# A change to a kernel

A Trainium2 kernel in raw Bass. Each change is traced through the code before it is run; then its result is given, and at the end why.

## The inputs

From the reference program:

~~~python
kernel_name = 'mk_metaformer_d1_conv_nchw256_r4_d8863b'
~~~

The reference program's inputs, by name, type and shape:

~~~text
x: float32 [16, 64, 56, 56]
L0_conv_weight: float32 [64, 64, 3, 3]
L0_conv_bias: float32 [64]
L0_ffn_W_gat: float32 [64, 16]
L0_ffn_att_src: float32 [4, 4]
L0_ffn_att_dst: float32 [4, 4]
L0_ffn_b_gat: float32 [16]
L0_ffn_ln_gamma: float32 [16]
L0_ffn_ln_beta: float32 [16]
L0_ffn_W1: float32 [4, 64, 128]
L0_ffn_b1: float32 [4, 128]
L0_ffn_W2: float32 [4, 128, 64]
L0_ffn_b2: float32 [4, 64]
L0_ffn_edge_index: int32 [2, 262144]
~~~

## The kernel

This version passes the check below. Parts that the changes do not touch are left out, as marked.

~~~python
from contextlib import ExitStack, contextmanager
import concourse.bass as bass
from concourse import mybir
F32 = mybir.dt.float32
BF16 = mybir.dt.bfloat16
F16 = mybir.dt.float16
I32 = mybir.dt.int32
U32 = mybir.dt.uint32
U16 = mybir.dt.uint16
ALU = mybir.AluOpType
ACT = mybir.ActivationFunctionType
AX = mybir.AxisListType
P = 128
B, CH, HGT, WID = 16, 64, 56, 56
HALF_ROWS = HGT // 2
HALF = HALF_ROWS * WID
CHUNKS = 4
CHUNK = HALF // CHUNKS
# ... lines 19 to 26 left out
PTOK = 98
# ... lines 28 to 37 left out
QUAD = P // CHUNKS
# ... lines 39 to 72 left out
UG = 8
# ... lines 74 to 76 left out
UNROLL = 4
MAX_UNITS = (EDGES + SG * NB * (RUN - 1) + NB * (U * P - RUN)) // (U * P)
NG = -(-MAX_UNITS // UG)
# ... lines 80 to 92 left out
EXPERTS, HID = 4, 128
# ... lines 94 to 98 left out
PAIR_Q = 2 * HGT * WID // P
PAIR_TURNS = PAIR_Q // GQ
assert PAIR_TURNS * GQ == PAIR_Q and PAIR_COUNT * PAIR_Q == NQ
class Signal:
    def __init__(self, sem):
        self.sem, self.base, self.k = sem, 0, 0
# ... lines 105 to 111 left out
def hold(eng, sem, value, turns):
    eng.wait_ge(sem, value)
    eng.sem_inc(turns, 1)
@contextmanager
def rolled(eng, start, stop, sig, per_trip):
    first = sig.value
    with eng.Fori(start, stop) as i:
        sig.base, sig.k = (i - start) * per_trip + first, 0
        yield i
        assert sig.k == per_trip, sig.k
    sig.base, sig.k = first + (stop - start) * per_trip, 0
def build(nc, x, conv_w, conv_b, w_gat, att_src, att_dst, b_gat, ln_g, ln_b, w1, b1, w2, b2, edges, out):
    ctx = ExitStack()
    with ctx:
        def sb(name, shape, dt=F32):
            return ctx.enter_context(nc.sbuf_tensor(name, shape, dt))
        def sems(names):
            return {n: ctx.enter_context(nc.semaphore(n)) for n in names.split()}
# ... lines 130 to 133 left out
        x1_d = dram("x1_d", [B * CHUNKS, P, CHUNK])
        t_d = dram("t_d", [B * CHUNKS, P, CHUNK])
        mlp_d = dram("mlp_d", [B * CHUNKS, P, EXPERTS, CHUNK])
# ... lines 137 to 163 left out
        b2s = sb("b2s", [P, EXPERTS])
# ... lines 165 to 168 left out
        A = ctx.enter_context(nc.psum_tensor("A", [P, 4, 512], F32))
        C = ctx.enter_context(nc.psum_tensor("C", [P, 4, 512], F32))
        with ExitStack() as ph:
            def tb(name, shape, dt=F32):
                return ph.enter_context(nc.sbuf_tensor(name, shape, dt))
# ... lines 174 to 245 left out
            sent = [ctx.enter_context(nc.semaphore(f"sent{k}")) for k in range(2)]
            block = ph.enter_context(nc.Block())
# ... lines 248 to 256 left out
            def _(sp):
# ... lines 258 to 266 left out
                for k, v in enumerate((b_gat, ln_g, ln_b)):
                    sp.dma_start(vecs[:, k, :], v.rearrange("(k f) -> k f", k=1).broadcast_to([P, FEAT])).then_inc(s["weights_loaded"], 16)
                for k, v in enumerate((att_src, att_dst)):
                    sp.dma_start(att[:, k, :], v.rearrange("(k h) d -> k (h d)", k=1).broadcast_to([P, FEAT])).then_inc(s["weights_loaded"], 16)
                sp.dma_start(b1s[:], b1.rearrange("e f -> f e"), allow_slow_non_contiguous=True).then_inc(s["weights_loaded"], 16)
                sp.dma_start(w2s[:], w2.rearrange("e f d -> f e d")).then_inc(s["weights_loaded"], 16)
                for k in range(2):
                    sp.dma_start(b2s[k * CH:(k + 1) * CH, :], b2.rearrange("e c -> c e"), allow_slow_non_contiguous=True).then_inc(s["weights_loaded"], 16)
# ... lines 275 to 279 left out
                def store_normed(i, k, more):
                    hold(sp, s["normed"], i * 2 * PARTS + (k + 1) * PARTS, s["sp_turns"])
# ... lines 282 to 298 left out
                def store_q(i, k, more):
                    hold(sp, s["quantised"], i * 2 + k + 1, s["sp_turns"])
# ... lines 301 to 318 left out
                def store_rows(b):
                    hold(sp, s["rows_ready"], b + 1, s["sp_turns"])
                    for h in range(2):
                        sp.dma_start(node_img[b, h], rows[:, :, h * ROW:(h + 1) * ROW]).then_inc(s["rows_stored"], 16)
                def store_pair(i, more):
                    for k in range(2):
                        b = i * 2 + k
                        hold(sp, s["summed"], b + 1, s["sp_turns"])
                        sp.dma_start(x1_d[bass.ds(b * CHUNKS, CHUNKS)].rearrange("c p n -> p c n"), X[k]).then_inc(s[f"x1_stored{k}"], 16)
                        if not (isinstance(b, int) and b == 0):
                            store_rows(b - 1)
                        hold(sp, s["tokens_ready"], b + 1, s["sp_turns"])
                        sp.dma_start(t_d[bass.ds(b * CHUNKS, CHUNKS)].rearrange("c p n -> p c n"), D[k]).then_inc(s[f"t_stored{k}"], 16)
                        if more:
                            hold(sp, s[f"x1_stored{k}"], i * 16 + 16, s["sp_turns"])
# ... lines 334 to 347 left out
            def _(pool):
# ... lines 349 to 353 left out
                link(pool, pool.affine_select(out=ident[:], in_=ident[:], compare_op=ALU.not_equal, fill=1.0, base=0,
# ... lines 355 to 358 left out
                for r in range(2):
                    link(pool, pool.affine_select(out=fold[:], in_=fold[:], compare_op=ALU.not_equal, fill=1.0, base=-r * CH,
# ... lines 361 to 363 left out
                link(pool, pool.affine_select(out=upto[:], in_=upto[:], compare_op=ALU.is_gt, fill=0.0, base=1,
                                              pattern=[[-1, P]], channel_multiplier=1), step)
                link(pool, pool.iota(scratch_i[:], pattern=[[1, P]], base=0, channel_multiplier=0), step)
                link(pool, pool.tensor_copy(lane[:], scratch_i[:]), step)
                link(pool, pool.iota(scratch_i[:, 0:ID_W], pattern=[[1, ID_W]], base=0, channel_multiplier=ID_W), step)
# ... lines 369 to 378 left out
                for c in range(CHUNKS):
                    for h in range(2):
                        link(pool, pool.affine_select(out=fan[:, h * CH:(h + 1) * CH], in_=fan[:, h * CH:(h + 1) * CH], compare_op=ALU.not_equal, fill=1.0,
                                                      base=-(c * QUAD + h), pattern=[[0, CH]], channel_multiplier=1), step)
# ... lines 383 to 390 left out
                link(pool, pool.iota(scratch_i[:, 0:RUN_COLS], pattern=[[P, RUN_COLS]], base=0, channel_multiplier=1), step)
                link(pool, pool.tensor_copy(run_no[:], scratch_i[:, 0:RUN_COLS]), step)
                link(pool, pool.tensor_copy(lane_h[:], lane[:].rearrange("p (l k) -> p l k", k=1).broadcast_to([P, P, LINE])), step)
                link(pool, pool.memset(pick[:], 0.0), step)
                for h in range(2):
                    mine = pick[:, :, h * CH:(h + 1) * CH]
                    for r in range(3):
                        link(pool, pool.affine_select(out=mine, in_=mine, compare_op=ALU.not_equal, fill=1.0, base=-(h * 3 + r) * EXPERTS,
# ... lines 399 to 404 left out
                with pool.Fori(0, SG // 2) as i:
                    for k in range(2):
                        hold(pool, s["group_slots"], i * 2 + k + 1, s["pool_turns"])
                        hold(pool, s["group_out"], i * 2 + k + 1, s["pool_turns"])
# ... lines 409 to 414 left out
            def part_of(u):
                b, part = u // PARTS, u % PARTS
                return b, b % 2, slice(part * PART_CHUNKS, (part + 1) * PART_CHUNKS), part
            def part_centred(pe, u):
# ... lines 419 to 422 left out
                for c in range(cs.start, cs.stop):
                    mm = pe.matmul(A[:, c, 0:CHUNK], centre[:], X[k][:, c, :], start=True, stop=True)
                mm.then_inc(s["mean_ready"], 1)
            def part_variance(pe, u):
# ... lines 427 to 429 left out
                for j in range(PTOK_TILES):
                    mm = pe.matmul(A[0:PTOK, cs.start, CHUNK + j * 2:CHUNK + (j + 1) * 2], squares[:, j * PTOK:(j + 1) * PTOK],
                                   halves[:].rearrange("p (h c) -> p h c", h=2)[:, :, 0], start=True, stop=True)
                mm.then_inc(s["var_ready"], 1)
            def part_spread(pe, u):
                b, k, cs, part = part_of(u)
                per = CHUNK // PTOK
                pe.wait_ge(s["rstd_ready"], u + 1)
                for j in range(PTOK_TILES):
                    for h in range(2):
                        mm = pe.matmul(A[h * CH:(h + 1) * CH, cs.start + j // per, (j % per) * PTOK:(j % per + 1) * PTOK],
                                       rstd1[:, part, j, h:h + 1].broadcast_to([PTOK, CH]), ident[0:PTOK, 0:PTOK], start=True, stop=True)
                mm.then_inc(s["rstd_spread"], 1)
            def rank_cols(q):
                return [slice((q % 2) * RANK_COLS + c * PSUM_COLS, (q % 2) * RANK_COLS + (c + 1) * PSUM_COLS) for c in range(RANK_COLS // PSUM_COLS)]
            def rank_step(pe, q):
# ... lines 446 to 451 left out
                for c, cols in enumerate(rank_cols(q)):
                    mm = pe.matmul(C[:, (q % 2) * 2 + c, :], twin_h[:, b:b + 1].broadcast_to([P, P]), base_h[:, cols], start=False, stop=True)
                mm.then_inc(s["rank_ready"], 1)
            def centred_of(pe, src_t, done):
                for c in range(CHUNKS):
                    mm = pe.matmul(A[:, c, 0:CHUNK], centre[:], src_t[:, c, :], start=True, stop=True)
# ... lines 458 to 465 left out
            def spread_rstd(pe, out_ps, done):
                for j in range(TOK_TILES):
                    for h in range(2):
                        mm = pe.matmul(out_ps[h * CH:(h + 1) * CH, j // 4, (j % 4) * TOK:(j % 4 + 1) * TOK],
                                       rstd[:, j, h:h + 1].broadcast_to([TOK, CH]), ident[0:TOK, 0:TOK], start=True, stop=True)
                mm.then_inc(done, 1)
            @block.tensor
            def _(pe):
# ... lines 474 to 483 left out
                for k in range(4):
                    mm = pe.matmul(A[:, k, 0:n], ones[0:TWIN, :], flat_count[0:TWIN, k * n:(k + 1) * n], start=True, stop=True)
# ... lines 486 to 491 left out
                def sort_step(g, k, j, part=None):
                    if part != 1:
                        if j == 0 and not (isinstance(g, int) and g < 2):
# ... lines 495 to 523 left out
                def convolve(i, k):
                    pe.wait_ge(s[f"c_loaded{k}"], i * 64 + 64)
                    for c in range(CHUNKS):
                        sums = A[:, c, 0:CHUNK].rearrange("p (r w) -> p r w", w=WID)
# ... lines 528 to 533 left out
                def project(b, k):
                    if not (isinstance(b, int) and b == 0):
# ... lines 536 to 541 left out
                def image_pair(i, last=False):
                    for k in range(2):
                        b, g = i * 2 + k, i * 2 + k + SG // 2 + 1
                        sorts = not (last and k == 1)
# ... lines 546 to 550 left out
                        for c in range(CHUNKS):
                            mm = pe.matmul(A[c * QUAD:(c + 1) * QUAD, 0, 0:CHUNK], thin[:], S[:, c, :], start=True, stop=True)
# ... lines 553 to 556 left out
                        for c in range(CHUNKS):
                            mm = pe.matmul(A[:, c, 0:CHUNK], fan[c * QUAD:(c + 1) * QUAD, :], std2[c * QUAD:(c + 1) * QUAD, :], start=True, stop=True)
# ... lines 559 to 572 left out
            def _(act):
# ... lines 574 to 576 left out
                def group_out(i, k):
                    act.wait_ge(s["step_sums"], i * 4 + k * 2 + 2)
                    if not (isinstance(i, int) and i == 0):
# ... lines 580 to 582 left out
                def deviations(eps, k, ready):
                    act.activation(dev[:].rearrange("p j h -> p (j h)"), C[0:TOK, k, VAR_AT:VAR_AT + 2 * TOK_TILES], ACT.Sqrt, bias=eps[0:TOK]).then_inc(ready, 1)
                def part_squares(u):
# ... lines 586 to 589 left out
                    act.copy(D[k][:, cs], A[:, cs, 0:CHUNK]).then_inc(s["centred"], 1)
                    act.activation(S[:, cs], A[:, cs, 0:CHUNK], ACT.Square).then_inc(s["squared"], 1)
                def part_deviations(u):
                    b, k, cs, part = part_of(u)
                    act.wait_ge(s["var_ready"], u + 1)
                    act.activation(dev1[:, part].rearrange("p j h -> p (j h)"), A[0:PTOK, cs.start, CHUNK:CHUNK + 2 * PTOK_TILES], ACT.Sqrt,
                                   bias=eps_c[0:PTOK]).then_inc(s["deviated"], 1)
# ... lines 597 to 607 left out
                def rows_out(b):
                    act.wait_ge(s["projected"], b + 1)
                    if not (isinstance(b, int) and b == 0):
                        act.wait_ge(s["rows_stored"], b * 32)
                    act.copy(rows[:].rearrange("p (k j) f -> p k (j f)", k=2), C[0:TOK, 2:4, 0:14 * ROW]).then_inc(s["rows_ready"], 1)
                def image_pair(i, last=False):
                    for k in range(2):
                        b = i * 2 + k
                        act.wait_ge(s["mean2_ready"], b + 1)
                        if not (isinstance(i, int) and i == 0):
                            act.wait_ge(s[f"t_stored{k}"], i * 16)
                        act.copy(D[k], A[:, :, 0:CHUNK]).then_inc(s["centred2"], 1)
                        act.activation(S[:], A[:, :, 0:CHUNK], ACT.Square).then_inc(s["squared2"], 1)
                        act.wait_ge(s["var2_ready"], b + 1)
                        act.activation(std2[:], A[:, 0, 0:CHUNK], ACT.Sqrt, bias=eps_t[:]).then_inc(s["deviated2"], 1)
                        if not (last and k == 1):
# ... lines 624 to 630 left out
            def _(dve):
# ... lines 632 to 654 left out
                dve.tensor_tensor(count[0:TWIN], fold[0:TWIN, 0:NB].rearrange("p (b k) -> p b k", k=1).broadcast_to([TWIN, NB, SG]),
                                  group_tot[0:TWIN].rearrange("p (k g) -> p k g", k=1).broadcast_to([TWIN, NB, SG]), ALU.mult).then_inc(s["counted"], 1)
# ... lines 657 to 665 left out
                L(dve.tensor_scalar(banks(runs_i), A[:, :, 0:n], float(RUN - 1), None, ALU.add))
# ... lines 667 to 677 left out
                L(dve.tensor_tensor(passed[:], end_b[:].rearrange("p (k n) -> p k n", k=1).broadcast_to([P, ID_W, NB]),
                                    unit_no[:].rearrange("p (n k) -> p n k", k=1).broadcast_to([P, ID_W, NB]), ALU.is_le))
# ... lines 680 to 683 left out
                L(dve.tensor_tensor(shift_g[:, :, 0:NB].rearrange("p g b -> p b g"), before,
                                    start_b[:].rearrange("p (b k) -> p b k", k=1).broadcast_to([P, NB, SG]), ALU.add))
# ... lines 686 to 695 left out
                L(dve.tensor_tensor(mine, local[:, :, 0:NB], fold[:, 0:NB].rearrange("p (k b) -> p k b", k=1).broadcast_to([P, SG, NB]), ALU.mult))
# ... lines 697 to 699 left out
                L(dve.scalar_tensor_tensor(out=base_i.rearrange("p (g t) -> p g t", g=SG),
                                           in0=group_base[:].rearrange("p (g k) -> p g k", k=1).broadcast_to([P, SG, SORT_TILES]),
# ... lines 702 to 710 left out
                def take(q):
# ... lines 712 to 718 left out
                    cols = slice(h * RANK_COLS, (h + 1) * RANK_COLS)
                    dve.copy_predicated(pos[:, cols], mask_h[:, b % 2, cols].bitcast(U16),
                                        C[:, h * 2:h * 2 + 2, :].rearrange("p k n -> p (k n)")).then_inc(s["ranks_taken"], 1)
                def one_hot_step(i, k, j, which=None):
                    g = i * 2 + k
                    if which != 1 and not (isinstance(g, int) and g == 0):
                        dve.wait_ge(s["step_sums"], g * 2 + j - 1)
                    cols = bass.ds((g * 2 + j) * STEP, STEP)
                    def over(v, n):
                        return v.rearrange("p (n k t) -> p n k t", k=1, t=LINE).broadcast_to([P, LINES, n, LINE])
                    def lanes(n):
                        return lane_h[:, 0:n, :].rearrange("p (k c) t -> p k c t", k=1).broadcast_to([P, LINES, n, LINE])
# ... lines 731 to 734 left out
                def spread_step(i, k, j):
                    for v in range(FIELDS):
                        dve.tensor_tensor(wide_rec[:, j, :, v], hot_col,
                                          rec[:, bass.ds(i * 4 + k * 2 + j, 1), v, :].rearrange("p k (n c t) -> p (k n) c t", c=1, t=LINE).broadcast_to([P, LINES, SLOT_COLS, LINE]),
                                          ALU.mult).then_inc(s["spread_steps"], 1)
                def group_places(i, k):
                    here = bass.ds(i * 2 + k, 1)
                    L(dve.tensor_tensor(reached[:], local[:, here, :].broadcast_to([P, RUN_COLS, BLKS]),
                                        run_no[:].rearrange("p (c k) -> p c k", k=1).broadcast_to([P, RUN_COLS, BLKS]), ALU.is_le))
                    L(dve.tensor_tensor(reached[:], reached[:], delta[:, here, :].broadcast_to([P, RUN_COLS, BLKS]), ALU.mult))
# ... lines 745 to 748 left out
                    if not (isinstance(i, int) and i == 0):
# ... lines 750 to 753 left out
                def quantise(vals, whole, quant, n):
                    def wide(v):
                        return v.rearrange("p (n k) -> p n k", k=1).broadcast_to([P, n, GROUP])
# ... lines 757 to 775 left out
                for h in range(2):
                    a = slice(h * CH, (h + 1) * CH)
# ... lines 778 to 789 left out
                def part_scale(u):
# ... lines 791 to 793 left out
                    dve.tensor_tensor(D[k][:, cs], D[k][:, cs], A[:, cs, 0:CHUNK], ALU.mult).then_inc(s["normed"], 1)
# ... lines 795 to 811 left out
                def quantise_chunk(i, k):
                    dve.wait_ge(s[f"f_loaded{k}"], i * 16 + 16)
                    if not (isinstance(i, int) and i == 0):
# ... lines 815 to 824 left out
                with rolled(dve, 1, QCHUNKS // 2, step, 2 * (9 + SORT_LINKS)) as i:
# ... lines 826 to 828 left out
                def image_pair(i, last=False):
                    for k in range(2):
                        b, at = i * 2 + k, (i + SG // 4 + k, 1 - k)
                        sorts = not (last and k == 1)
# ... lines 833 to 835 left out
                        dve.scalar_tensor_tensor(out=X[k], in0=A[:, :, 0:CHUNK], scalar=cbias[:], in1=X[k],
# ... lines 837 to 848 left out
                        dve.tensor_tensor(D[k], D[k], A[:, :, 0:CHUNK], ALU.mult).then_inc(s["tokens_ready"], 1)
# ... lines 850 to 852 left out
                with rolled(dve, 1, B // 2 - 1, step, 2 * SORT_LINKS) as i:
                    image_pair(i)
                image_pair(B // 2 - 1, True)
        late = ctx.enter_context(ExitStack())
        acc = late.enter_context(nc.sbuf_tensor("acc", [P, NQ, VALS], F32))
        na = late.enter_context(nc.sbuf_tensor("na", [P, NQ, HEADS], F32))
        nb = late.enter_context(nc.sbuf_tensor("nb", [P, NQ, HEADS], F32))
        with ExitStack() as ph:
            def tb(name, shape, dt=F32):
                return ph.enter_context(nc.sbuf_tensor(name, shape, dt))
# ... lines 863 to 873 left out
            lo_hot = tb("lo_hot", [P, UNROLL, G, P])
            hi_hot = tb("hi_hot", [P, UNROLL, G, HI])
            lo_hot_t = tb("lo_hot_t", [P, G, P])
            dst_rows = tb("dst_rows", [P, 2, UG, HI, HEADS])
            gath = tb("gath", [P, BUFS, G, ROW])
            picked = tb("picked", [P, G, HEADS, HI])
# ... lines 880 to 893 stand in the diff
            vals = V[:, 0:G * VALS].rearrange("p (t v) -> p t v", t=G)
            dst_damp = V[:, G * VALS:G * (VALS + HEADS)].rearrange("p (t f) -> p t f", t=G)
            lane_v = V[:, G * (VALS + HEADS):G * (VALS + HEADS) + P]
            assert G * (VALS + HEADS) + P <= 512
            def over_nodes(v, n):
                return v.rearrange("p (k f) -> p k f", k=1).broadcast_to([P, NQ, n])
            def bank_of(u):
                return 1 + u // 2 % 2, u % 2 * HI * VALS
            def unit_blocks(eng, g):
                return nc.values_load_multi_w_load_instructions(
                    blk_row[0:1, bass.ds(g * UG, UG)], engines=[eng.engine], min_val=0, max_val=NQ - HI,
                    skip_runtime_bounds_check_because="the blocks are clamped to the last one where they are made")[1]
            MLP_CHUNKS = B * CHUNKS
            MLP_TRIPS = MLP_CHUNKS * 2 // UNROLL
            TRIPS = (NG - 3) // UNROLL
            LAST = NG - TRIPS * UNROLL
            assert LAST_UNITS % 2 == 0 and MLP_TRIPS <= TRIPS and UG % 4 == 0 and LAST >= 3
# ... lines 911 to 913 left out
            def _(sp):
# ... lines 915 to 918 left out
                    n = NQ // 4
                    sp.dma_start(nodes[:, k * n:(k + 1) * n, :], node_d.rearrange("(q l) f -> l q f", l=P)[:, k * n:(k + 1) * n, :]).then_inc(s["nodes_loaded"], 16)
                sp.wait_ge(s["factors_ready"], 2)
                for k in range(4):
                    n = NQ // 4
# ... lines 924 to 933 stand in the diff
                for g in range(NG):
                    if g == BUFS:
                        pool.wait_ge(s["table_stored"], 64)
                    if g >= BUFS:
                        pool.wait_ge(s["rows_used"], g - BUFS + 1)
# ... lines 939 to 943 left out
            def _(act):
# ... lines 945 to 949 left out
                def raw_factors(g):
                    act.wait_ge(s["gaps_ready"], 1)
                    act.wait_ge(gathered[g], G * 16)
                    for h in range(HEADS):
                        act.activation(gath[:, g, :, FEAT + HEADS + h], gath[:, g, :, FEAT + h], ACT.Exp, bias=fast_gap[:, h:h + 1]).then_inc(s["raw_fast"], 1)
                    act.wait_ge(s["raw_fast"], (g + 1) * HEADS)
                    for h in range(HEADS):
                        act.activation(gath[:, g, :, FEAT + h], gath[:, g, :, FEAT + h], ACT.Exp, bias=slow_gap[:, h:h + 1], scale=0.2).then_inc(s["raw_ready"], 1)
                def turned_copy(g, half):
                    act.wait_ge(s["turned"], g * 2 + half + 1)
                    if not (isinstance(g, int) and g == 0):
                        act.wait_ge(s["picked_ready"], g * 2 - 1 + half)
                    for c in range(2):
                        t = half * G // 2 + c * 4
                        act.copy(lo_hot_t[:, t:t + 4, :].rearrange("p t e -> p (t e)"), A[:, c, :]).then_inc(s["turned_copied"], 1)
                def gelu(m, h, e):
# ... lines 966 to 982 stand in the diff
                        act.sem_inc(s["act_turns2"], 1)
                    qs = unit_blocks(act, g)
                    for v in range(UG):
                        act.copy(dst_rows[:, k % 2, v], damp[:, bass.ds(qs[v], HI), :]).then_inc(s["dst_rows_ready"], 1)
# ... lines 987 to 1011 stand in the diff
                    stage_dst(k, k)
                for g in range(2):
                    for half in range(2):
                        turned_copy(g, half)
# ... lines 1016 to 1018 left out
                for k in range(UNROLL):
                    body(0, k, True)
                    if k + 2 < BUFS:
                        raw_factors(k + 2)
# ... lines 1023 to 1035 stand in the diff
                pe.transpose(C[0:HEADS, 1, 0:P], amax[:], ident[:]).then_inc(s["amax_turned"], 1)
                pe.wait_ge(s["amax_diag"], 1)
                pe.matmul(A[:, 3, 0:HEADS], ones[0:HEADS, :], amax_d[:], start=True, stop=True).then_inc(s["amax_spread"], 1)
                def turn(g, k, half):
                    if half == 0:
                        pe.wait_ge(s["lo_hot_ready"], g + 1)
                    if not (isinstance(g, int) and g == 0 and half == 0):
                        pe.wait_ge(s["turned_copied"], g * 4 + half * 2)
                    for j in range(G // 2):
                        mm = pe.transpose(A[:, j // 4, (j % 4) * P:(j % 4 + 1) * P], lo_hot[:, k, half * G // 2 + j, :], ident[:])
                    mm.then_inc(s["turned"], 1)
                def pick_dst(g, k, half):
                    pe.wait_ge(s["turned_copied"], g * 4 + half * 2 + 2)
                    if half == 0 and not (isinstance(g, int) and g == 0):
                        pe.wait_ge(s["picked_read"], g)
                    pe.wait_ge(s["dst_rows_ready"], g * UG + (half + 1) * UG // 2)
# ... lines 1052 to 1055 left out
                def scatter(g, k, pairs):
                    if pairs[0] == 0:
                        pe.wait_ge(s["spread_ready"], g + 1)
                    for w in pairs:
                        if isinstance(g, int) and g == NG - 1 and 2 * w >= LAST_UNITS:
                            break
                        if w >= 2 or not (isinstance(g, int) and g == 0):
                            pe.wait_ge(s["pair_added"], g * PAIRS + w - 1)
                        for u in range(2 * w, 2 * w + 2):
                            bank, at = bank_of(u)
                            for j in range(U):
                                mm = pe.matmul(C[:, bank, at:at + HI * VALS], lo_hot[:, k % UNROLL, u * U + j, :],
                                               spread[:, u * U + j].rearrange("p h v -> p (h v)"), start=(j == 0), stop=(j == U - 1))
                        mm.then_inc(s["scattered"], 1)
                def up(m, h, e):
                    a = slice(h * CH, (h + 1) * CH)
                    if e == 0:
                        pe.wait_ge(s[f"t_loaded{h}"], m * 16 + 16)
                    pe.matmul(A[:, 2, 0:CHUNK], w1s[a, e, :], T[a, :], start=True, stop=True).then_inc(s["hidden"], 1)
                    if e == EXPERTS - 1:
                        pe.wait_ge(s["hidden"], (m * 2 + h) * EXPERTS + EXPERTS)
                        pe.sem_inc(s[f"t_used{h}"], 1)
                def down(m, h, e):
                    v = (m * 2 + h) * EXPERTS + e
                    pe.wait_ge(s["gelu_ready"], v + 1)
                    if not (isinstance(m, int) and m == 0 and h == 0 and e == 0):
                        pe.wait_ge(s["expert_out"], v)
                    pe.matmul(A[h * CH:(h + 1) * CH, 3, 0:CHUNK], w2s[:, e, :], hid[:], start=True, stop=True).then_inc(s["expert_done"], 1)
                def body(i, k, with_mlp, last=False):
                    g, k2 = i * UNROLL + k, (k + 2) % UNROLL
                    m, h = i * (UNROLL // 2) + k // 2, k % 2
                    turns = not last or k + 2 < LAST
                    def mlp_step(e):
                        if with_mlp:
                            if e:
                                down(m, h, e - 1)
                            if e < EXPERTS:
                                up(m, h, e)
                    mlp_step(0)
                    scatter(g, k, range(0, PAIRS // 2))
                    mlp_step(1)
                    if turns:
                        turn(g + 2, k2, 0)
                    mlp_step(2)
                    scatter(g, k, range(PAIRS // 2, PAIRS))
                    mlp_step(3)
                    if turns:
                        turn(g + 2, k2, 1)
                        pick_dst(g + 2, k2, 0)
                    mlp_step(4)
                    if turns:
                        pick_dst(g + 2, k2, 1)
# ... lines 1108 to 1113 left out
                for k in range(UNROLL):
                    body(0, k, True)
                with pe.Fori(1, MLP_TRIPS) as i:
                    for k in range(UNROLL):
                        body(i, k, True)
                with pe.Fori(MLP_TRIPS, TRIPS) as i:
                    for k in range(UNROLL):
                        body(i, k, False)
                for k in range(LAST):
                    body(TRIPS, k, False, True)
            @block.vector
            def _(dve):
# ... lines 1126 to 1132 left out
                def field(v, dt):
                    for h in range(PARTS_U):
                        a = slice(h * RUN_ROWS, (h + 1) * RUN_ROWS)
# ... lines 1136 to 1150 left out
                def one_hots(g, k):
                    L(dve.tensor_tensor(hi_hot[:, k], lane_v[:, 1:HI + 1].rearrange("p (k h) -> p k h", k=1).broadcast_to([P, G, HI]),
                                        hi[:, bass.ds(g * G, G)].rearrange("p (t k) -> p t k", k=1).broadcast_to([P, G, HI]), ALU.is_equal))
                    dve.tensor_tensor(lo_hot[:, k], lane_v.rearrange("p (k h) -> p k h", k=1).broadcast_to([P, G, P]),
                                      lo[:, bass.ds(g * G, G)].rearrange("p (t k) -> p t k", k=1).broadcast_to([P, G, P]),
# ... lines 1156 to 1165 left out
                L(dve.tensor_copy(amax[:], A[:, 3, 0:HEADS]))
# ... lines 1167 to 1177 left out
                for h in range(HEADS):
                    L(dve.tensor_tensor(acc[:, :, h * DIM:(h + 1) * DIM], nodes[:, :, h * DIM:(h + 1) * DIM],
                                        nb[:, :, h:h + 1].broadcast_to([P, NQ, DIM]), ALU.mult))
                def pick_damp(g, k):
                    dve.wait_ge(s["picked_ready"], g * 2 + 2)
                    dve.tensor_tensor(picked[:], C[:, 0, 0:G * HI * HEADS].rearrange("p (t h f) -> p t f h", t=G, h=HI),
                                      hi_hot[:, k].rearrange("p t (k h) -> p t k h", k=1).broadcast_to([P, G, HEADS, HI]),
# ... lines 1185 to 1187 left out
                def weigh(g, i, k):
                    weight = vals[:, :, FEAT:VALS]
                    if isinstance(g, int) and g < BUFS:
                        dve.wait_ge(s["raw_ready"], (g + 1) * HEADS)
                    elif isinstance(g, int) and g == NG - 1:
                        dve.wait_ge(gathered[g % BUFS], g // BUFS * (G * 16) + LAST_TILES * 16)
                    else:
                        dve.wait_ge(gathered[k % BUFS], (i * (UNROLL // BUFS) + k // BUFS + 1) * (G * 16))
                    L(dve.tensor_tensor(weight, gath[:, k % BUFS, :, FEAT:FEAT + HEADS], dst_damp, ALU.mult))
                    L(dve.tensor_tensor(weight, gath[:, k % BUFS, :, FEAT + HEADS:ROW], weight, ALU.max))
                    dve.tensor_tensor(vals[:, :, 0:FEAT].rearrange("p t (h d) -> p t h d", h=HEADS),
                                      gath[:, k % BUFS, :, 0:FEAT].rearrange("p t (h d) -> p t h d", h=HEADS),
                                      weight.rearrange("p t (h k) -> p t h k", k=1).broadcast_to([P, G, HEADS, DIM]),
                                      ALU.mult).then_inc(s["rows_used"], 1)
                def spread_out(g, k):
                    dve.wait_ge(s["rows_used"], g + 1)
                    dve.tensor_tensor(spread[:], hi_hot[:, k].rearrange("p t (h k) -> p t h k", k=1).broadcast_to([P, G, HI, VALS]),
                                      vals.rearrange("p t (k v) -> p t k v", k=1).broadcast_to([P, G, HI, VALS]),
                                      ALU.mult).then_inc(s["spread_ready"], 1)
                def add_up(g):
                    qs = unit_blocks(dve, g)
                    for u in range(LAST_UNITS if isinstance(g, int) and g == NG - 1 else UG):
                        bank, at = bank_of(u)
                        if u % 2 == 0:
                            dve.wait_ge(s["scattered"], g * PAIRS + u // 2 + 1)
                        here = acc[:, bass.ds(qs[u], HI), :]
# ... lines 1214 to 1224 stand in the diff
                    if left >= 1:
                        weigh(g + 1, i + (k + 1) // UNROLL, (k + 1) % UNROLL)
                        spread_out(g + 1, (k + 1) % UNROLL)
                pick_damp(0, 0)
# ... lines 1229 to 1270 stand in the diff
            @block.sync
            def _(sp):
# ... lines 1273 to 1291 stand in the diff
                    half = p % 2
                    rows = gate_d.rearrange("k q e l -> e (k q) l")
                    low, high = gate_t[0:3 * EXPERTS, half], gate_t[3 * EXPERTS:2 * 3 * EXPERTS, half].rearrange("e q l -> e (q l)")
                    q0, first = p * PAIR_Q, P - SHIFT_L
                    act.dma_start(low, rows[:, q0:q0 + PAIR_Q, :]).then_inc(s[f"gate_loaded{half}"], 16)
                    act.dma_start(high[:, 0:first], rows[:, q0 + SHIFT_Q, SHIFT_L:P]).then_inc(s[f"gate_loaded{half}"], 16)
                    act.dma_start(high[:, first:first + (PAIR_Q - SHIFT_Q - 1) * P].rearrange("e (q l) -> e q l", l=P),
# ... lines 1299 to 1304 left out
                act.activation(na[:, :, 1], na[:, :, 0], ACT.Sqrt, bias=eps_t[:], scale=1.0 / FEAT).then_inc(s["sqrt_ready"], 1)
# ... lines 1306 to 1315 left out
                def gates_in(p):
                    for i in range(p * PAIR_TURNS, (p + 1) * PAIR_TURNS):
                        act.wait_ge(*stored(i))
                    if p >= 2:
                        act.wait_ge(s["gate_ready"], (p - 1) * PER * 2)
# ... lines 1321 to 1329 left out
            def _(pe):
# ... lines 1331 to 1336 left out
                def spread_gates(p):
                    pe.wait_ge(s[f"gate_loaded{p % 2}"], (p // 2 + 1) * 48)
                    for n in range(p * PER, (p + 1) * PER):
                        at = (n % PER) // CHUNKS * HGT * WID + n % CHUNKS * CHUNK
                        for j in range(2):
                            w = n * 2 + j
                            if w >= 3:
                                pe.wait_ge(s["gated_ready"], w - 2)
                            for e in range(2):
                                mm = pe.matmul(sums_of[w % 3][:, e], pick[:, 2 * j + e, :], gate_t[:, p % 2].rearrange("e q l -> e (q l)")[:, at:at + CHUNK],
                                               start=True, stop=True)
                            mm.then_inc(s["gate_ready"], 1)
# ... lines 1349 to 1353 left out
                        turn_gates(p + EARLY)
            @block.gpsimd
            def _(pool):
                for e in range(EXPERTS):
                    pool.memset(rank[:, :, e], float(EXPERTS - 1 - e)).then_inc(s["ranks_begun"], 1)
# ... lines 1359 to 1373 stand in the diff
                def L(instr):
                    link(dve, instr, step)
                L(dve.tensor_reduce(beta[:], vecs[:, 2, :].rearrange("p (h d) -> p d h", h=HEADS), AX.X, ALU.add))
                def over(v, m):
                    return v.rearrange("p (k f) -> p k f", k=1).broadcast_to([P, NQ, m])
                def wide(v, m):
                    return v.broadcast_to([P, NQ, m])
# ... lines 1381 to 1385 left out
                L(dve.tensor_tensor(by_head, by_head, logit.rearrange("p q (h d) -> p q h d", d=1).broadcast_to([P, NQ, HEADS, DIM]), ALU.mult))
# ... lines 1387 to 1401 left out
                top, total = acc[:, :, 8:9], acc[:, :, 9]
# ... lines 1403 to 1405 left out
                dve.wait_ge(s["ranks_begun"], EXPERTS)
# ... lines 1407 to 1414 left out
                L(dve.tensor_reduce(total, logit, AX.X, ALU.add))
                L(dve.reciprocal(acc[:, :, 8], total))
                L(dve.tensor_tensor(logit, logit, wide(top, EXPERTS), ALU.mult))
                for a, z in SPLITS:
                    q = slice(a * PAIR_Q, z * PAIR_Q)
                    for r in range(3):
                        part = parts[:, q, r * EXPERTS:(r + 1) * EXPERTS]
                        if r < 2:
                            L(dve.tensor_copy(part, logit[:, q]))
                            L(dve.tensor_tensor(logit[:, q], logit[:, q], part, ALU.subtract))
# ... lines 1425 to 1431 stand in the diff
                        w = n * 2 + j
                        dve.wait_ge(s["gate_ready"], w + 1)
                        dve.tensor_tensor(gated[:, n % 2, 2 * j:2 * j + 2], mlp[:, n % NBUF, 2 * j:2 * j + 2], sums_of[w % 3], ALU.mult).then_inc(s["gated_ready"], 1)
# ... lines 1435 to 1441 stand in the diff
def kernel(**inputs):
    import numpy as _np
    import concourse.bacc as _bacc
    from concourse.bass_utils import run_bass_kernel_spmd as _run
    nc = _bacc.Bacc("TRN2", target_bir_lowering=False, num_devices=1)
# ... lines 1447 to 1455 left out
~~~

## The check

Each version is built for the chip and then run in the instruction-level simulator with its race detector on. The run must end, and the outputs must be finite and agree with the reference within bounds. A version can fail by a data race, a semaphore race, a deadlock, NaN or inf, wrong values, a read of memory that it has not written, or a refusal by the build. The simulator fills memory that was never written with NaN and refuses most reads of bytes that still belong to an earlier tile.

## Change 1, to the kernel above

~~~diff
--- before.py
+++ after.py
@@ -880,14 +880,15 @@
             spread = tb("spread", [P, G, HI, VALS])
             T = tb("T", [P, CHUNK])
             hid = tb("hid", [P, CHUNK])
-            mlp = tb("mlp", [P, EXPERTS, CHUNK])
+            mlp = tb("mlp", [P, 2, EXPERTS, CHUNK])
+            base = tb("base", [P, CHUNK])
             s = sems(
                 "nodes_loaded sorted_loaded src_ready pair_added vstep2 gaps_ready raw_fast raw_ready amax_rows amax_turned amax_diag amax_spread src_gaps dst_gaps damp_ready factors_ready "
                 "table_stored lo_hot_ready dst_rows_ready turned turned_copied picked_ready picked_read rows_used "
                 "spread_ready scattered sp_turns2 act_turns2 "
-                "t_loaded0 t_loaded1 t_used0 t_used1 hidden gelu_ready expert_done expert_out"
+                "t_loaded0 t_loaded1 t_used0 t_used1 base_loaded0 base_loaded1 based hidden gelu_ready expert_done expert_out"
             )
-            mlp_stored = [ctx.enter_context(nc.semaphore(f"mlp_stored{h}")) for h in range(2)]
+            mlp_stored = [ctx.enter_context(nc.semaphore(f"mlp_stored{b}{h}")) for b in range(2) for h in range(2)]
             gathered = [ctx.enter_context(nc.semaphore(f"gathered{k}")) for k in range(BUFS)]
             block = ph.enter_context(nc.Block())
             V = C[:, 3, :]
@@ -924,10 +925,13 @@
                     sp.dma_start(tab_d.rearrange("(q l) f -> l q f", l=P)[:, k * n:(k + 1) * n, :], nodes[:, k * n:(k + 1) * n, :]).then_inc(s["table_stored"], 16)
                 for h in range(2):
                     sp.dma_start(T[h * CH:(h + 1) * CH], t_d[0, h * CH:(h + 1) * CH]).then_inc(s[f"t_loaded{h}"], 16)
+                    sp.dma_start(base[h * CH:(h + 1) * CH], x1_d[0, h * CH:(h + 1) * CH]).then_inc(s[f"base_loaded{h}"], 16)
                 with sp.Fori(1, MLP_CHUNKS) as m:
                     for h in range(2):
                         hold(sp, s[f"t_used{h}"], m, s["sp_turns2"])
                         sp.dma_start(T[h * CH:(h + 1) * CH], t_d[m, h * CH:(h + 1) * CH]).then_inc(s[f"t_loaded{h}"], 16)
+                        hold(sp, s["based"], m * 2 + h - 1, s["sp_turns2"])
+                        sp.dma_start(base[h * CH:(h + 1) * CH], x1_d[m, h * CH:(h + 1) * CH]).then_inc(s[f"base_loaded{h}"], 16)
             @block.gpsimd
             def _(pool):
                 pool.wait_ge(s["src_ready"], 1)
@@ -966,17 +970,18 @@
                     v = (m * 2 + h) * EXPERTS + e
                     act.wait_ge(s["hidden"], v + 1)
                     act.activation(hid[:], A[:, 2, 0:CHUNK], ACT.Gelu, bias=b1s[:, e:e + 1]).then_inc(s["gelu_ready"], 1)
-                def expert_out(m, h, e):
+                def expert_out(i, m, h, e, b, first):
                     v = (m * 2 + h) * EXPERTS + e
                     a = slice(h * CH, (h + 1) * CH)
-                    if e == 0 and not (isinstance(m, int) and m == 0):
-                        act.wait_ge(mlp_stored[h], m * 16)
+                    if e == 0 and not first:
+                        act.wait_ge(mlp_stored[b * 2 + h], i * 16)
                     act.wait_ge(s["expert_done"], v + 1)
-                    act.activation(mlp[a, e, :], A[a, 3, 0:CHUNK], ACT.Identity, bias=b2s[a, e:e + 1]).then_inc(s["expert_out"], 1)
-                    if e == EXPERTS - 1:
-                        act.wait_ge(s["expert_out"], (m * 2 + h) * EXPERTS + EXPERTS)
-                        act.sem_inc(s["act_turns2"], 1)
-                        act.dma_start(mlp_d[m, a].rearrange("p e n -> p (e n)"), mlp[a].rearrange("p e n -> p (e n)")).then_inc(mlp_stored[h], 16)
+                    act.activation(mlp[a, b, e, :], A[a, 3, 0:CHUNK], ACT.Identity, bias=b2s[a, e:e + 1]).then_inc(s["expert_out"], 1)
+                def store_experts(m, h, b):
+                    a = slice(h * CH, (h + 1) * CH)
+                    act.wait_ge(s["based"], m * 2 + h + 1)
+                    act.sem_inc(s["act_turns2"], 1)
+                    act.dma_start(mlp_d[m, a].rearrange("p e n -> p (e n)"), mlp[a, b].rearrange("p e n -> p (e n)")).then_inc(mlp_stored[b * 2 + h], 16)
                 def stage_dst(g, k):
                     if not (isinstance(g, int) and g < 2):
                         act.wait_ge(s["picked_ready"], g * 2 - 2)
@@ -987,25 +992,28 @@
                 def body(i, k, with_mlp, last=False):
                     g = i * UNROLL + k
                     m, h = i * (UNROLL // 2) + k // 2, k % 2
+                    first = isinstance(i, int) and i == 0
                     left = LAST - 1 - k if last else UNROLL
                     if with_mlp:
                         gelu(m, h, 0)
                     if left >= 3:
                         stage_dst(g + 3, k + 3)
                     if with_mlp:
-                        expert_out(m, h, 0)
+                        expert_out(i, m, h, 0, k // 2, first)
                         gelu(m, h, 1)
-                        expert_out(m, h, 1)
+                        expert_out(i, m, h, 1, k // 2, first)
                         gelu(m, h, 2)
                     if left >= 2:
                         turned_copy(g + 2, 0)
                     if with_mlp:
-                        expert_out(m, h, 2)
+                        expert_out(i, m, h, 2, k // 2, first)
                         gelu(m, h, 3)
                     if left >= 2:
                         turned_copy(g + 2, 1)
                     if with_mlp:
-                        expert_out(m, h, 3)
+                        expert_out(i, m, h, 3, k // 2, first)
+                        if not first or k:
+                            store_experts(m if h else m - 1, 1 - h, (k - 1) % UNROLL // 2)
                 act.wait_ge(s["sorted_loaded"], 16 * (PARTS_U + 1))
                 act.wait_ge(s["damp_ready"], 1)
                 for k in range(2):
@@ -1023,13 +1031,14 @@
                 with act.Fori(1, MLP_TRIPS) as i:
                     for k in range(UNROLL):
                         body(i, k, True)
+                store_experts(MLP_CHUNKS - 1, 1, 1)
                 with act.Fori(MLP_TRIPS, TRIPS) as i:
                     for k in range(UNROLL):
                         body(i, k, False)
                 for k in range(LAST):
                     body(TRIPS, k, False, True)
-                for h in range(2):
-                    act.wait_ge(mlp_stored[h], MLP_CHUNKS * 16)
+                for h in range(4):
+                    act.wait_ge(mlp_stored[h], MLP_CHUNKS // 2 * 16)
             @block.tensor
             def _(pe):
                 pe.wait_ge(s["amax_rows"], 1)
@@ -1214,11 +1223,20 @@
                         L(dve.tensor_tensor(here, here, C[:, bank, at:at + HI * VALS].rearrange("p (h v) -> p h v", h=HI), ALU.add))
                         if u % 2:
                             dve.sem_inc(s["pair_added"], 1)
-                def body(i, k, last=False):
+                def add_base(m, h, b):
+                    a = slice(h * CH, (h + 1) * CH)
+                    dve.wait_ge(s["expert_out"], (m * 2 + h + 1) * EXPERTS)
+                    dve.wait_ge(s[f"base_loaded{h}"], (m + 1) * 16)
+                    dve.tensor_tensor(mlp[a, b], mlp[a, b], base[a, :].rearrange("p (k n) -> p k n", k=1).broadcast_to([CH, EXPERTS, CHUNK]),
+                                      ALU.add).then_inc(s["based"], 1)
+                def body(i, k, with_mlp, last=False):
                     g = i * UNROLL + k
+                    m, h = i * (UNROLL // 2) + k // 2, k % 2
                     left = LAST - 1 - k if last else UNROLL
                     if left >= 2:
                         one_hots(g + 2, (k + 2) % UNROLL)
+                    if with_mlp and not (isinstance(i, int) and i == 0 and k == 0):
+                        add_base(m if h else m - 1, 1 - h, (k - 1) % UNROLL // 2)
                     if left >= 1:
                         pick_damp(g + 1, (k + 1) % UNROLL)
                     add_up(g)
@@ -1229,42 +1247,44 @@
                 weigh(0, 0, 0)
                 spread_out(0, 0)
                 for k in range(UNROLL):
-                    body(0, k)
-                with rolled(dve, 1, TRIPS, step, UNROLL * (4 + UG)) as i:
+                    body(0, k, True)
+                with rolled(dve, 1, MLP_TRIPS, step, UNROLL * (4 + UG)) as i:
                     for k in range(UNROLL):
-                        body(i, k)
+                        body(i, k, True)
+                add_base(MLP_CHUNKS - 1, 1, 1)
+                with rolled(dve, MLP_TRIPS, TRIPS, step, UNROLL * (4 + UG)) as i:
+                    for k in range(UNROLL):
+                        body(i, k, False)
                 for k in range(LAST):
-                    body(TRIPS, k, True)
+                    body(TRIPS, k, False, True)
         with ExitStack() as ph:
             def tb(name, shape, dt=F32):
                 return ph.enter_context(nc.sbuf_tensor(name, shape, dt))
-            NBUF = 10
+            NBUF, NOUT = 11, 4
             scaled = tb("scaled", [P, NQ, FEAT])
             gate_t = scaled[0:2 * 3 * EXPERTS].rearrange("p q f -> p (q f)").bitcast(BF16).rearrange("p (h q l) -> p h q l", h=2, q=PAIR_Q)
             gate_rows = tb("gate_rows", [GQ * 3 * EXPERTS, GATE_BUFS, P], BF16)
             beta = tb("beta", [P, EXPERTS])
             mlp = tb("mlp3", [P, NBUF, EXPERTS, CHUNK])
-            X1 = tb("X1", [P, NBUF, CHUNK])
+            total = tb("total", [P, NOUT, CHUNK])
             gated = tb("gated", [P, 2, EXPERTS, CHUNK])
             pairs = tb("pairs", [P, 2, 2, CHUNK])
             parts = tb("parts", [P, NQ, 3 * EXPERTS], BF16)
             rank = pairs[:].rearrange("p b j n -> p (b j n)").rearrange("p (q e) -> p q e", e=EXPERTS)
-            four = tb("four", [P, 2, CHUNK])
             s = sems("vstep3 scaled_ready sqvar_ready squares_ready sqrt_ready exp_in exp_ready gates_split gates_turned gates_copied "
-                     "ranks_begun gate_ready gated_ready paired_v paired_p added summed3 gate_loaded0 gate_loaded1")
+                     "ranks_begun gate_ready gated_ready paired_v paired_p summed3 gate_loaded0 gate_loaded1")
             gate_stored = [ctx.enter_context(nc.semaphore(f"gate_stored{k}")) for k in range(GATE_BUFS)]
             chunk_in = [ctx.enter_context(nc.semaphore(f"chunk_in{k}")) for k in range(NBUF)]
-            chunk_out = [ctx.enter_context(nc.semaphore(f"chunk_out{k}")) for k in range(NBUF)]
+            chunk_out = [ctx.enter_context(nc.semaphore(f"chunk_out{k}")) for k in range(NOUT)]
             block = ph.enter_context(nc.Block())
             PER = 2 * CHUNKS
             STEPS = B * CHUNKS
-            LAG = 2
             SHIFT_Q, SHIFT_L = HALF // P, HALF % P
             out_rows = out.rearrange("b c (s k r) w -> b k s c (r w)", s=2, k=CHUNKS)
             sums_of = (A[:, 0:2, 0:CHUNK], A[:, 2:4, 0:CHUNK], C[:, 0:2, 0:CHUNK])
             turned_of = (C[0:GQ * 3 * EXPERTS, 2, 0:P // 2].bitcast(BF16), C[0:GQ * 3 * EXPERTS, 3, 0:P // 2].bitcast(BF16))
             def pair_on_gpsimd(n):
-                return n % 4 == 2
+                return n % 2 == 1
             def paired(n):
                 theirs = pair_on_gpsimd(n)
                 return s["paired_p" if theirs else "paired_v"], sum(pair_on_gpsimd(m) == theirs for m in range(n + 1))
@@ -1273,19 +1293,22 @@
                 def load(n):
                     k = n % NBUF
                     sp.dma_start(mlp[:, k], mlp_d[n]).then_inc(chunk_in[k], 16)
-                    sp.dma_start(X1[:, k], x1_d[n]).then_inc(chunk_in[k], 16)
+                def store(n):
+                    k = n % NOUT
+                    sp.wait_ge(s["summed3"], n + 1)
+                    for h in range(2):
+                        sp.dma_start(out_rows[n // CHUNKS, n % CHUNKS, h], total[h * CH:(h + 1) * CH, k]).then_inc(chunk_out[k], 16)
                 for n in range(NBUF):
                     load(n)
                 for n in range(STEPS):
-                    k = n % NBUF
-                    sp.wait_ge(s["summed3"], n + 1)
-                    for h in range(2):
-                        sp.dma_start(out_rows[n // CHUNKS, n % CHUNKS, h], X1[h * CH:(h + 1) * CH, k]).then_inc(chunk_out[k], 16)
-                    if n >= LAG and n - LAG + NBUF < STEPS:
-                        sp.wait_ge(chunk_out[(n - LAG) % NBUF], 32 * ((n - LAG) // NBUF + 1))
-                        load(n - LAG + NBUF)
-                for k in range(NBUF):
-                    sp.wait_ge(chunk_out[k], 32 * len(range(k, STEPS, NBUF)))
+                    if n + NBUF < STEPS:
+                        sp.wait_ge(s["gated_ready"], n * 2 + 2)
+                        load(n + NBUF)
+                    if n:
+                        store(n - 1)
+                store(STEPS - 1)
+                for k in range(NOUT):
+                    sp.wait_ge(chunk_out[k], 32 * len(range(k, STEPS, NOUT)))
             @block.scalar
             def _(act):
                 def load_gates(p):
@@ -1359,15 +1382,13 @@
                 for n in range(STEPS):
                     if pair_on_gpsimd(n):
                         pool.wait_ge(s["gated_ready"], n * 2 + 2)
-                        pool.wait_ge(s["added"], n - 1)
+                        if n >= 2:
+                            pool.wait_ge(s["summed3"], n - 1)
                         pool.tensor_tensor(pairs[:, n % 2], gated[:, n % 2, 0:2], gated[:, n % 2, 2:4], ALU.add).then_inc(s["paired_p"], 1)
                     pool.wait_ge(*paired(n))
-                    if n >= 2:
-                        pool.wait_ge(s["summed3"], n - 1)
-                    pool.tensor_tensor(four[:, n % 2], pairs[:, n % 2, 0], pairs[:, n % 2, 1], ALU.add).then_inc(s["added"], 1)
-                    pool.wait_ge(s["added"], n + 1)
-                    pool.wait_ge(chunk_in[n % NBUF], (n // NBUF + 1) * 32)
-                    pool.tensor_tensor(X1[:, n % NBUF], X1[:, n % NBUF], four[:, n % 2], ALU.add).then_inc(s["summed3"], 1)
+                    if n >= NOUT:
+                        pool.wait_ge(chunk_out[n % NOUT], 32 * (n // NOUT))
+                    pool.tensor_tensor(total[:, n % NOUT], pairs[:, n % 2, 0], pairs[:, n % 2, 1], ALU.add).then_inc(s["summed3"], 1)
             @block.vector
             def _(dve):
                 step = Signal(s["vstep3"])
@@ -1425,7 +1446,7 @@
                         else:
                             dve.tensor_copy(part, logit[:, q]).then_inc(s["gates_split"], 1)
                 for n in range(STEPS):
-                    dve.wait_ge(chunk_in[n % NBUF], (n // NBUF + 1) * 32)
+                    dve.wait_ge(chunk_in[n % NBUF], (n // NBUF + 1) * 16)
                     if n >= 2:
                         dve.wait_ge(*paired(n - 2))
                     for j in range(2):
@@ -1435,7 +1456,7 @@
                     if not pair_on_gpsimd(n):
                         dve.wait_ge(s["gated_ready"], n * 2 + 2)
                         if n >= 2:
-                            dve.wait_ge(s["added"], n - 1)
+                            dve.wait_ge(s["summed3"], n - 1)
                         dve.tensor_tensor(pairs[:, n % 2], gated[:, n % 2, 0:2], gated[:, n % 2, 2:4], ALU.add).then_inc(s["paired_v"], 1)
 _INS = ['x', 'L0_conv_weight', 'L0_conv_bias', 'L0_ffn_W_gat', 'L0_ffn_att_src', 'L0_ffn_att_dst', 'L0_ffn_b_gat',
         'L0_ffn_ln_gamma', 'L0_ffn_ln_beta', 'L0_ffn_W1', 'L0_ffn_b1', 'L0_ffn_W2', 'L0_ffn_b2', 'L0_ffn_edge_index']
~~~

### Trace

1. The diff, hunk by hunk.
 - Phase 2 tiles: `mlp` gets a dim of 2, `base` is new; semaphores `base_loaded0/1` and `based` are new, and `mlp_stored` goes from 2 to 4.
 - SP: loads `base` halves from `x1_d`, paced by `based`.
 - ACT: `expert_out` indexes buffer `b`; the store moves to `store_experts`, one unit late; a trailing store and the final waits change.
 - DVE: `add_base` is new; the loop is split at `MLP_TRIPS`.
 - Phase 3 tiles: `NBUF` 11, `total` with `NOUT=4`; `X1`, `four` and `added` go; `chunk_out` is sized by `NOUT`; pool pairs odd n.
 - SP: loads paced by `gated_ready`, stores one step late.
 - Pool: one add into `total`. DVE: `chunk_in` counts 16, `added` becomes `summed3`.

2. Arithmetic meaning. Does adding x1 to every expert before gating give x1 once? The result is sum_e g_e*(mlp_e + x1), so the gates must sum to 1. The printed lines `L(dve.tensor_reduce(total, logit, AX.X, ALU.add))`, `L(dve.reciprocal(acc[:, :, 8], total))` and `logit * wide(top, EXPERTS)` normalise exactly the gates that are then split into three bf16 parts. The sum is 1 to rounding. Partition layout: the old code added `X1[:, k]` to `four` elementwise at the same n, so `x1_d[n]` and `mlp_d[n]` agree by partition and column. The meaning holds.

3. Indices of the delayed units. CHUNK is 392, MLP_CHUNKS 64, MLP_TRIPS 32. Let w = 2m+h. Trip 1: k=0 has m=2, h=0, handling (1, 1) with b = 3//2 = 1; k=1 handles (2, 0, b 0); k=2 has m=3, handling (2, 1, b 0); k=3 handles (3, 0, b 1). Each is unit w-1 with b = chunk%2. Trip 0, k=0 is skipped on both engines, and (63, 1, 1) follows the loop on both. All 128 units are covered.

4. Reuse of `mlp`. Does a write reach a buffer still being stored? `act.wait_ge(mlp_stored[b * 2 + h], i * 16)`: before trip i, buffer (b,h) has had i stores. At i=1, k=0 it wants 16, the store of (0,0), issued in body(0,1). The semaphore list is built b outer, h inner, matching `b*2+h`. Each semaphore carries one store at a time. At the end each has 32 stores, 512, which equals `MLP_CHUNKS // 2 * 16`. Closed.

5. Data order around `add_base`. DVE waits `expert_out` at 4w' + 4 for unit w', so all four experts are written; it waits `base_loaded{h}` at 16(m+1). It increments `based`, unit w' giving w'+1. `store_experts` waits `m * 2 + h + 1`, the same number, so the DMA reads after the add. Operands: `mlp[a, b]` and `base[a, :]` both start at partition 0 or 64, so the two SBUF inputs share a quadrant, which the Trainium skill's Vector engine page asks for; shapes are [64, 4, 392], with the base broadcast.

6. Reuse of `base`. SP reloads half h for chunk m after `based` >= 2m+h-1. The previous user of that half is unit 2m+h-2, which raises `based` to exactly that. m=1, h=0 wants 1; m=63, h=1 wants 126, unit 125. One load per half semaphore is in flight. The last load is waited for by the last `add_base` (1024), so none outlives the phase.

7. Does `x1_d` hold its data by phase 2? It is written in phase 1 under `x1_stored{k}`. The closing waits of that SP program are left out. Phase 2 rebinds `s` to new semaphores, and the source `X` sits in storage the printed reads of phase 1 own; the passing phase 3 read `x1_d` too. No printed line shows a fault.

8. Could the new waits make a cycle? ACT body w ends waiting for DVE body w's `add_base`. That sits after `one_hots(g+2)` and before `pick_damp`, and needs `expert_out` of unit w-1, from ACT body w-1. Those outputs need PE body w-1's `down`, the last after `pick_dst(g+1)`, which wants `picked_read` from DVE body w-1's `pick_damp(g)`. That precedes DVE body w. DVE body w-1 also needs `scatter(g-1)` in PE body w-1, whose preceding `up`/`down` steps need ACT body w-1's gelus; ACT's wait in body w-1 is at its end and is met by DVE body w-1's early `add_base`. SP: T of unit w+1 is issued after `based` >= w-1, which DVE body w-1 gives, while PE needs it in body w+1. Every edge goes backward in bodies. After the loop, ACT waits 128; DVE body 127 needs from ACT only what ACT already issued in bodies up to 127. No cycle.

9. The `rolled` counts. `add_base` uses no `link`, so the per-trip `UNROLL * (4 + UG)` is unchanged, and `rolled` carries `first` across two loops. Closed.

10. Phase 3 loads. Slot n%11 is refilled for n+11 after `gated_ready` >= 2n+2, both gating reads of n. DVE waits 16*(n//11+1): n=0 wants 16, n=11 wants 32, n=63 wants 96; slot 8 gets loads 8, 19, 30, 41, 52 and 63, six. Exact.

11. Phase 3 output. `total[:, n % 4]` is written after `chunk_out` >= 32*(n//4); n=4 wants 32, both halves of store 0. Store n-1 waits `summed3` >= n. Final waits want 32*16 per slot. `total` in the DVE program is a local name there; pool and SP see the tile. Pool writes each slot before its store reads it.

12. Pairs. Odd n belongs to pool (`pairs[:, 1]`), even to DVE (`pairs[:, 0]`). Both wait `summed3` >= n-1, meaning total n-2 has read the slot. `gated[n%2]` is rewritten after `paired(n-2)`. `rank` aliases `pairs`: pool's first write at n=1 follows `gated_ready` >= 4, and DVE's linked rank work precedes gating. Pool touches only SBUF.

13. Phase 3 cycle: pool n waits store n-4, issued in SP trip n-3 after gating n-3; gating n-3 needs pairs n-5. This always points backward.

14. Space and semaphores. Phase 2 grows by 6272+1568 = 7840 bytes per partition; the total cannot be formed because tile lines are left out. Phase 3 shrinks by 6272. Semaphores: +5 in phase 2, -6 in phase 3.

15. Forecast. The riskiest new access is DVE's in-place add on `mlp` between ACT's writes and the store; `expert_out`, `based` and `mlp_stored` close it. The residue is unseen space in phase 2 and the unseen end of phase 1. A pass is expected.

Verdict before the run: it passes the check (chance of passing: 87 in 100).

### Result

The version passed the check.

## Why change 1 passed

A near version failed with a semaphore race:

~~~text
SemaphoreRace: Activation (I-13254) waits for semaphore $204 mlp_stored0 >= 16, which can be met by Activation (I-12929) (incremented it to 16) and also by Activation (I-13144) (incremented it to 32): on hardware the wait may pass after either.
~~~

From that version to this one (the hunks that bear on the fault; 2 others are left out):

~~~diff
--- before.py
+++ after.py
@@ -889,5 +889,5 @@
                 "t_loaded0 t_loaded1 t_used0 t_used1 base_loaded0 base_loaded1 based hidden gelu_ready expert_done expert_out"
             )
-            mlp_stored = [ctx.enter_context(nc.semaphore(f"mlp_stored{h}")) for h in range(2)]
+            mlp_stored = [ctx.enter_context(nc.semaphore(f"mlp_stored{b}{h}")) for b in range(2) for h in range(2)]
             gathered = [ctx.enter_context(nc.semaphore(f"gathered{k}")) for k in range(BUFS)]
             block = ph.enter_context(nc.Block())
@@ -971,9 +971,9 @@
                     act.wait_ge(s["hidden"], v + 1)
                     act.activation(hid[:], A[:, 2, 0:CHUNK], ACT.Gelu, bias=b1s[:, e:e + 1]).then_inc(s["gelu_ready"], 1)
-                def expert_out(m, h, e, b, first=False):
+                def expert_out(i, m, h, e, b, first):
                     v = (m * 2 + h) * EXPERTS + e
                     a = slice(h * CH, (h + 1) * CH)
                     if e == 0 and not first:
-                        act.wait_ge(mlp_stored[h], (m - 1) * 16)
+                        act.wait_ge(mlp_stored[b * 2 + h], i * 16)
                     act.wait_ge(s["expert_done"], v + 1)
                     act.activation(mlp[a, b, e, :], A[a, 3, 0:CHUNK], ACT.Identity, bias=b2s[a, e:e + 1]).then_inc(s["expert_out"], 1)
@@ -982,5 +982,5 @@
                     act.wait_ge(s["based"], m * 2 + h + 1)
                     act.sem_inc(s["act_turns2"], 1)
-                    act.dma_start(mlp_d[m, a].rearrange("p e n -> p (e n)"), mlp[a, b].rearrange("p e n -> p (e n)")).then_inc(mlp_stored[h], 16)
+                    act.dma_start(mlp_d[m, a].rearrange("p e n -> p (e n)"), mlp[a, b].rearrange("p e n -> p (e n)")).then_inc(mlp_stored[b * 2 + h], 16)
                 def stage_dst(g, k):
                     if not (isinstance(g, int) and g < 2):
~~~

The tightest place is the reuse of the doubled `mlp` buffer. Stores now leave one unit late, and with two buffers two stores of one half can be in flight while ACT prepares the next unit. The lines that keep this right are the four semaphores, one per buffer and half, with `act.wait_ge(mlp_stored[b * 2 + h], i * 16)`. In trip 1, k=0, the wait for 16 on buffer (0,0) can be met only by the store of chunk 0. The next store on that semaphore, chunk 2, is issued one body later, after this wait.

The near version kept one semaphore per half and waited `(m - 1) * 16`. At m=2, h=0 it asked for 16 while the store of chunk 1, issued in the body before, could also be in flight. The message fits: `mlp_stored0 >= 16` could be met by the increment to 16 and by the one to 32. The chunks are likely, since the message gives only instruction ids.

The message supplies the checker's rule. The Trainium skill's DMA page supplies the chip's: engines finish independently, so two DMAs on one semaphore can fill the count before the first has landed. ACT could then overwrite bytes still being stored (not run).

The trace in hindsight. Step 4 decided it: "Each semaphore carries one store at a time" is the property that the near version lacked.

Step 4: "before trip i, buffer (b,h) has had i stores" fails for (1,1). Its store for chunk 1 is issued in trip 1, k=0, so it has had i-1 before trip i; the i-th still precedes the k=3 wait. Step 8: "Every edge goes backward in bodies" contradicts its own opening, where ACT body w waits for DVE body w; the order remains acyclic.

Step 7 (the end of phase 1) and step 14 (the phase 2 total) rested on left-out lines; the pass settles both for the build and the simulator only.

To carry over. When a change double-buffers a tile and delays its store, check that each wait on a store semaphore counts every DMA on it that is ordered neither after the wait nor after the DMAs that the wait counts, as the waits on `chunk_out` count both halves. One semaphore per in-flight slot, not one per stream, is a simple way to get this.
